# Expert phase: the loads of normalised rows, first-layer weights and second-layer weights split into four pieces each, with new semaphore counts

A Trainium2 kernel in raw Bass, reviewed for correctness before it was run.

## The reference

~~~python
import numpy as np
import jax
import jax.numpy as jnp
def _softmax(x, axis=-1):
    return jax.nn.softmax(x, axis=axis)
def _gelu(x):
    return jax.nn.gelu(x, approximate=True)
def _silu(x):
    return jax.nn.silu(x)
def _sigmoid(x):
    return jax.nn.sigmoid(x)
def _layernorm(x, axis=-1, eps=1e-05):
    m = jnp.mean(x, axis=axis, keepdims=True)
    v = jnp.var(x, axis=axis, keepdims=True)
    return (x - m) / jnp.sqrt(v + eps)
def _scatter_add(tgt, idx, src, axis=0):
    return tgt.at[idx].add(src)
def _segment_sum(src, seg, n):
    return jax.ops.segment_sum(src, seg, n)
kernel_name = 'mk_xattn_ffn_d1_seqx_r2_0ffeea'
def setup_inputs(seed: int=0):
    np.random.seed(seed)
    _w = jnp.asarray
    def _rec_inputs():
        import jax
        import jax.numpy as jnp
        _rk = jax.random.key(seed)
        x = -0.0002928 + 1 * jax.random.normal(jax.random.fold_in(_rk, 1), (4, 1024, 512), jnp.float32)
        _lenS = 1024 - jax.random.randint(jax.random.fold_in(_rk, 7), (4,), 0, max(1, 1024 // 4) + 1, jnp.int32)
        _lenS2 = 1024 - jax.random.randint(jax.random.fold_in(_rk, 8), (4,), 0, max(1, 1024 // 4) + 1, jnp.int32)
        _ctx_1024P = jax.random.normal(jax.random.fold_in(_rk, 11), (4, 16, 512), jnp.float32)
        _ctx_1024c = jax.random.dirichlet(jax.random.fold_in(_rk, 511), 0.3 * jnp.ones((16,), jnp.float32), (4, 1024))
        _ctx_1024t = jnp.einsum('bsk,bkd->bsd', _ctx_1024c, _ctx_1024P)
        _ctx_1024t = _ctx_1024t * jax.lax.rsqrt(jnp.mean(jnp.square(_ctx_1024t)) + 1e-12) * 0.953939
        ctx_1024 = -1.39393e-06 + 0.999914 * (_ctx_1024t + 0.3 * jax.random.normal(jax.random.fold_in(_rk, 611), (4, 1024, 512), jnp.float32))
        return (x, ctx_1024)
    x, ctx_1024 = _rec_inputs()
    def _L0_xattn_setup():
        import jax, jax.numpy as jnp
        import numpy as np
        EMBED_PHI = 512
        EMBED_F = 512
        HIDDEN_F = 512
        N_HEADS = 16
        B, S = (2, 1024)
        key = jax.random.key(seed)
        ks = jax.random.split(key, 9)
        sphi = 1.0 / np.sqrt(EMBED_PHI)
        sf = 1.0 / np.sqrt(EMBED_F)
        sh = 1.0 / np.sqrt(HIDDEN_F)
        return {'q': jax.random.normal(ks[0], (B, S, EMBED_PHI), jnp.float32), 'k': jax.random.normal(ks[1], (B, S, EMBED_PHI), jnp.float32), 'v': jax.random.normal(ks[2], (B, S, EMBED_F), jnp.float32), 'Wq': jax.random.normal(ks[3], (HIDDEN_F, EMBED_PHI), jnp.float32) * sphi, 'Wk': jax.random.normal(ks[4], (HIDDEN_F, EMBED_PHI), jnp.float32) * sphi, 'Wv': jax.random.normal(ks[5], (HIDDEN_F, EMBED_F), jnp.float32) * sf, 'bv': jax.random.normal(ks[6], (HIDDEN_F,), jnp.float32) * sf, 'Wo': jax.random.normal(ks[7], (EMBED_F, HIDDEN_F), jnp.float32) * sh, 'bo': jax.random.normal(ks[8], (EMBED_F,), jnp.float32) * sh}
    _L0_xattn_all = _L0_xattn_setup()
    _L0_xattn_in = {k: v for k, v in _L0_xattn_all.items() if k in ('Wq', 'Wk', 'Wv', 'bv', 'Wo', 'bo')}
    del _L0_xattn_all
    def _L0_ffn_setup():
        import jax, jax.numpy as jnp
        import numpy as np
        DM = 512
        NEXPERTS = 32
        EXPERTSETS = 4
        EXPERTSIZE = 32
        BATCH, SEQ = (4, 1024)
        key = jax.random.key(seed)
        k0, k1, k2, k3 = jax.random.split(key, 4)
        scale = 0.02
        x = jax.random.normal(k0, (BATCH, SEQ, DM), jnp.float32)
        controller = jax.random.normal(k1, (DM, NEXPERTS, EXPERTSETS), jnp.float32) * scale
        f1 = jax.random.normal(k2, (DM, NEXPERTS, EXPERTSETS, EXPERTSIZE), jnp.float32) * scale
        bias = jnp.zeros((NEXPERTS, EXPERTSETS, EXPERTSIZE), jnp.float32)
        f2 = jax.random.normal(k3, (NEXPERTS, EXPERTSETS, EXPERTSIZE, DM), jnp.float32) * scale
        return {'x': x, 'controller': controller, 'f1': f1, 'bias': bias, 'f2': f2}
    _L0_ffn_all = _L0_ffn_setup()
    _L0_ffn_in = {k: v for k, v in _L0_ffn_all.items() if k in ('controller', 'f1', 'bias', 'f2')}
    del _L0_ffn_all
    return {'x': x, 'ctx_1024': ctx_1024, 'L0_xattn_Wq': _L0_xattn_in['Wq'], 'L0_xattn_Wk': _L0_xattn_in['Wk'], 'L0_xattn_Wv': _L0_xattn_in['Wv'], 'L0_xattn_bv': _L0_xattn_in['bv'], 'L0_xattn_Wo': _L0_xattn_in['Wo'], 'L0_xattn_bo': _L0_xattn_in['bo'], 'L0_ffn_controller': _L0_ffn_in['controller'], 'L0_ffn_f1': _L0_ffn_in['f1'], 'L0_ffn_bias': _L0_ffn_in['bias'], 'L0_ffn_f2': _L0_ffn_in['f2']}
def reference(x, ctx_1024, L0_xattn_Wq, L0_xattn_Wk, L0_xattn_Wv, L0_xattn_bv, L0_xattn_Wo, L0_xattn_bo, L0_ffn_controller, L0_ffn_f1, L0_ffn_bias, L0_ffn_f2):
    import jax
    import jax.numpy as jnp
    def _L0_xattn_ref(q, k, v, Wq, Wk, Wv, bv, Wo, bo):
        import jax, jax.numpy as jnp
        import numpy as np
        EMBED_PHI = 512
        EMBED_F = 512
        HIDDEN_F = 512
        N_HEADS = 16
        B, S = (2, 1024)
        Bq, Sq, _ = q.shape
        hd = HIDDEN_F // N_HEADS
        scale = 1.0 / np.sqrt(hd)
        qh = (q @ Wq.T).reshape(Bq, Sq, N_HEADS, hd).transpose(0, 2, 1, 3)
        kh = (k @ Wk.T).reshape(Bq, Sq, N_HEADS, hd).transpose(0, 2, 1, 3)
        vh = (v @ Wv.T + bv).reshape(Bq, Sq, N_HEADS, hd).transpose(0, 2, 1, 3)
        scores = jnp.einsum('bhsd,bhtd->bhst', qh, kh) * scale
        mask = jnp.triu(jnp.ones((Sq, Sq), dtype=bool), k=0).at[0, 0].set(False)
        scores = jnp.where(mask, -jnp.inf, scores)
        probs = jax.nn.softmax(scores, axis=-1)
        out = jnp.einsum('bhst,bhtd->bhsd', probs, vh)
        out = out.transpose(0, 2, 1, 3).reshape(Bq, Sq, HIDDEN_F)
        return out @ Wo.T + bo
    def _L0_ffn_ref(x, controller, f1, bias, f2):
        import jax, jax.numpy as jnp
        import numpy as np
        DM = 512
        NEXPERTS = 32
        EXPERTSETS = 4
        EXPERTSIZE = 32
        BATCH, SEQ = (4, 1024)
        B, L, d = x.shape
        t = controller.shape[1]
        g = L // t
        grouped = x.reshape(B, g, t, d)
        logits = jnp.einsum('bgtd,des->bgtes', grouped, controller)
        tie = jnp.linspace(0.0, 1e-06, t, dtype=logits.dtype).reshape(t, 1, 1)
        logits = logits + tie
        perm = (logits == jnp.max(logits, axis=-3, keepdims=True)).astype(x.dtype)
        perm = jax.lax.stop_gradient(perm)
        dispatched = jnp.einsum('bgtd,bgtes->bgesd', grouped, perm)
        inner = jax.nn.relu(jnp.einsum('bgesd,desf->bgesf', dispatched, f1) + bias)
        intermediate = jnp.einsum('bgesf,esfd->bgesd', inner, f2)
        out = jnp.einsum('bgesd,bgtes->bgtd', intermediate, perm)
        return out.reshape(B, L, d)
    x = x + _L0_xattn_ref(_layernorm(x, axis=-1), ctx_1024, ctx_1024, L0_xattn_Wq, L0_xattn_Wk, L0_xattn_Wv, L0_xattn_bv, L0_xattn_Wo, L0_xattn_bo)
    x = x + _L0_ffn_ref(_layernorm(x, axis=-1), L0_ffn_controller, L0_ffn_f1, L0_ffn_bias, L0_ffn_f2)
    return x
_drawn_inputs = setup_inputs
def setup_inputs(seed=0):
    import zlib
    import numpy as np
    out = dict(_drawn_inputs(seed))
    spreads = {'L0_ffn_bias': (0.0, 0.588)}
    factors = {}
    for name, (base, spread) in spreads.items():
        noise = np.random.default_rng([zlib.crc32(name.encode()), seed]).standard_normal(out[name].shape)
        drawn = base * np.exp(spread * noise) if base else spread * noise
        out[name] = jnp.asarray(drawn.astype(out[name].dtype))
    for name, factor in factors.items():
        out[name] = (out[name] * factor).astype(out[name].dtype)
    return out
~~~

## The kernel before

This version passed the check below.

Parts that the change does not touch are left out, as marked.

~~~python
from contextlib import ExitStack
import concourse.bass as bass
from concourse import mybir
F32 = mybir.dt.float32
F32R = mybir.dt.float32r
BF16 = mybir.dt.bfloat16
ALU = mybir.AluOpType
ACT = mybir.ActivationFunctionType
AX = mybir.AxisListType
P = 128
B, S, D = 4, 1024, 512
H, HD = 16, 32
HG = 4
NG = H // HG
T = B * S
CH = 512
NCH = T // CH
KD = D // P
TT = CH // P
E, ES = 32, 4
NE = E * ES
F = 32
GT = E
NGR = T // GT
E4 = NE // 4
EPS = 1e-5
SCALE = float(HD) ** -0.5
MASKED = -1e30
SLOTS = 3
class Plan:
    pass
def scratch(nc):
    m = Plan()
    m.q_hi = nc.dram_tensor("q_hi", (NG, P, T), F32).ap()
    m.q_lo = nc.dram_tensor("q_lo", (NG, P, T), F32).ap()
    m.k_hi = nc.dram_tensor("k_hi", (NG, P, T), F32).ap()
    m.k_lo = nc.dram_tensor("k_lo", (NG, P, T), F32).ap()
    m.mean_rstd = nc.dram_tensor("mean_rstd_rows", (NCH, TT, 2, P), F32).ap()
    m.v = nc.dram_tensor("v_rows", (T, D), F32).ap()
    m.o = nc.dram_tensor("o_t", (NG, P, T), F32).ap()
    m.pick = nc.dram_tensor("pick_rows", (T // P, NE, P), F32).ap()
    m.x2 = nc.dram_tensor("x_mid", (T, D), F32).ap()
    m.xn = nc.dram_tensor("x_mid_norm", (T, D), F32).ap()
# ... lines 44 to 46 left out
def project_and_attend(nc, a, m):
    NIT = B * NG
    ST = S // P
    R = 3 * HD
    NB = CH // 32
    LOADS = 10 * 16
    STEPS = [(0, 0), (0, 3), (0, 1), (0, 2)] + [(1, j) for j in (4, 0, 5, 1, 6, 2, 7, 3)]
    NS = len(STEPS)
    SPAN = [(max(CH * sh, P * j), CH * (sh + 1) - max(CH * sh, P * j)) for sh, j in STEPS]
    TOGETHER = [CH // w if w <= CH // 2 else 1 for _, w in SPAN]
    UNITS = [HG // n for n in TOGETHER]
    UNIT0 = [sum(UNITS[:k]) for k in range(NS + 1)]
    DIAG = [k for k, (sh, j) in enumerate(STEPS) if P * j >= CH * sh]
    CHUNKS = [(h, i, 0, (i + 1) * P, True) for h in range(HG) for i in range(ST // 2)]
    EARLY = len(CHUNKS)
# ... lines 62 to 65 left out
    NC = len(CHUNKS)
    TRIED = [sum(c[3] for c in CHUNKS[:n] if c[4]) for n in range(NC + 1)]
    GROUPS = [[k, k + 1] for k in range(0, NS, 2)]
    SLOTS_P = 4
    MASK0 = {k: sum(UNITS[i] for i in DIAG[:n]) for n, k in enumerate(DIAG)}
    MASKS = sum(UNITS[k] for k in DIAG)
    FULL = [k for k, (sh, j) in enumerate(STEPS) if P * j < CH * sh]
    JOINS = len(FULL) - 1
    FULL_AFTER = {6: 1, 8: 2, 10: 3}
    FETCH = 4
    INVERSIONS = {1: 1, 3: 0}
    TURN_SLOT = 2
# ... lines 78 to 95 left out
    PER, EARLY_AT = shares()
    TAKES = [PER] * (NIT - 1) + [[0] * len(GROUPS)]
# ... lines 98 to 102 left out
    SPOTS = [(c, at) for c in range(3, NCH - 1) for at in (0, 1, 4, 5, 6, 7, 8, 9, 10, 11)] + [(NCH - 1, at) for at in range(8)]
    assert len(SPOTS) == NC
    OURS = {spot: n for n, spot in enumerate(SPOTS)}
    TURN_AT = SPOTS[EARLY + 1]
    AHEAD = [(k, h) for k in GROUPS[0] for h in range(HG)]
    RINGS = {}
    with ExitStack() as ctx:
        def sb(name, shape, dt):
            return ctx.enter_context(nc.sbuf_tensor(name, shape, dt))
        def put(name, shape, dt, offset):
            return nc.alloc_sbuf_tensor_at(name, shape, dt, offset=offset)
        def sem(name):
            return ctx.enter_context(nc.semaphore(name))
# ... lines 116 to 153 left out
        TILE = KD * CH * 4
# ... lines 155 to 182 left out
        bank = ctx.enter_context(nc.psum_tensor("p2_bank", [P, 8, 512], F32))
        SR, MR = 3, 3
        SB, MX, OB, DB = 0, 3, 6, 7
        VB, FB, KB = 0, 2, 4
# ... lines 187 to 246 left out
        GPC = 12
        APC = 8
        CHAIN = 8
        HALVES = [slice(0, KD // 2), slice(KD // 2, KD)]
# ... lines 251 to 292 left out
        with nc.Block() as block:
            @block.sync
            def _(sp):
# ... lines 296 to 333 left out
                for c in range(NCH):
                    if c + 1 < NCH:
                        sp.wait_ge(chain, c * CHAIN + 1)
                        sp.dma_start(x_in[:], xr[c + 1]).then_inc(x_loaded, 16)
                        if c == 0:
                            sp.wait_ge(piece_lo, 2 * KD)
                        else:
                            sp.wait_ge(c_lo_done, c)
                        sp.dma_start(c_in[:], cr[c + 1]).then_inc(c_loaded, 16)
                    else:
                        sp.wait_ge(chain, c * CHAIN + 1)
                        sp.wait_ge(c_lo_done, c)
                        fetch_k(sp, 1, slice(0, S), loaded[1])
                    if c == 2:
                        first_round()
# ... lines 349 to 354 left out
                    if c + 1 < NCH:
                        sp.dma_start(x_t[:], xt[c + 1]).then_inc(x_t_loaded, 16)
                        moments_out(c + 1)
                    else:
                        fetch_q(sp, 1, 0, loaded[1])
                        fetch_q(sp, 1, 1, loaded[1])
# ... lines 361 to 382 left out
            def _(pool):
# ... lines 384 to 393 left out
                def mask(it, k):
                    e0, m = ident[:, 0:1], TOGETHER[k]
                    for u in range(UNITS[k]):
                        pool.wait_ge(exp_done, it * UNIT0[NS] + UNIT0[k] + u + 1)
                        if STEPS[k][1] == 0:
                            pool.tensor_tensor(pt[:, k % SLOTS_P, u, 0:1], e0, e0, ALU.mult)
                            part = pt[:, k % SLOTS_P, u, 1:P]
                            pool.affine_select(part, part, [[1, P - 1]], ALU.is_ge, 0.0, base=0,
                                               channel_multiplier=-1).then_inc(masked, 1)
                        else:
                            part = pt[:, k % SLOTS_P, u * m:(u + 1) * m, 0:P]
                            pool.affine_select(part, part, [[0, m], [1, P]], ALU.is_ge, 0.0, base=-1,
                                               channel_multiplier=-1).then_inc(masked, 1)
                def join(it, n):
                    if n == 1 and it > 0:
                        pool.wait_ge(step_done, it * NS)
                    for h in range(HG):
                        pool.wait_ge(exp_done, it * UNIT0[NS] + UNIT0[FULL[n]] + h + 1)
                        if n > 1:
                            pool.wait_ge(joined, (it * JOINS + n - 2) * HG + h + 1)
                        first = pt[:, FULL[0] % SLOTS_P, h] if n == 1 else p_sum[:, h]
                        pool.tensor_tensor(p_sum[:, h], first, pt[:, FULL[n] % SLOTS_P, h], ALU.add).then_inc(joined, 1)
                def divide(it, half):
# ... lines 417 to 421 left out
                for it in range(NIT):
                    for k in DIAG:
                        mask(it, k)
                        if k in (4, 8):
                            half = 1 if k == 4 else 0
                            if it - half >= 0:
                                divide(it - half, half)
# ... lines 429 to 432 left out
            def _(dve):
# ... lines 434 to 484 left out
                def maximum(n):
# ... lines 486 to 491 left out
                    dve.wait_ge(mx_filled, n + 1)
                    to = mx_e if c < EARLY else mx_ab[:, int(t0 > 0)]
                    col = h * (ST // 2) + i % (ST // 2)
                    got = bank[:, RINGS["chunk", n][0], 0:w]
                    if diag:
                        scrap = tried[:, TRIED[c]:TRIED[c] + w]
                        if it == 0:
                            scrap = tried0[:, n % 4, 0:w]
                            if n >= 4:
                                dve.wait_ge(mx_read, n - 3)
                        dve.tensor_tensor_reduce(scrap, got, ban0[:] if i == 0 else ban[:, CH - w:CH],
                                                 1.0, -3e38, ALU.add, ALU.max, to[:, col:col + 1]).then_inc(mx_read, 1)
                    else:
                        dve.tensor_reduce(to[:, col:col + 1], got, AX.X, ALU.max).then_inc(mx_read, 1)
                    if c == NC - 1:
# ... lines 507 to 582 left out
            def _(act):
# ... lines 584 to 596 left out
                def take(it, half):
# ... lines 598 to 600 left out
                    act.copy(o_sb[:, half], bank[:, OB]).then_inc(o_read, 1)
                    act.wait_ge(step_done, it * NS + (4 if half == 0 else NS))
                    act.copy(d_sb[:, half], bank[:, DB]).then_inc(o_read, 1)
                def exponential(it, k, u):
# ... lines 605 to 670 left out
            def _(pe):
# ... lines 672 to 690 left out
                def turn(t):
                    it, late = t // 2, t % 2
                    if late:
                        pe.wait_ge(mx_ready, it + 1)
                    else:
                        pe.wait_ge(mx_read, it * NC + EARLY)
                    to = reuse("turn", t)
                    pe.transpose(bank[0:HG * ST // 2, to, 0:P], (mx_l if late else mx_e)[:], ident[:]).then_inc(mx_turned, 1)
                def score(it, k, h):
                    slot, (sh, j), m = it % SLOTS, STEPS[k], TOGETHER[k]
# ... lines 701 to 703 left out
                    if h == 0 and k in (0, 4):
                        pe.wait_ge(m_placed, 16 * (2 * it + (1 if k == 0 else 2)))
                    if n >= SR and h % m == 0:
                        pe.wait_ge(exp_done, n - SR + 1)
# ... lines 708 to 711 left out
                def values(it, k):
# ... lines 713 to 720 left out
                    for h in range(HG):
                        if k in DIAG:
                            pe.wait_ge(masked, it * MASKS + MASK0[k] + h // TOGETHER[k] + 1)
                        else:
                            pe.wait_ge(exp_done, it * UNIT0[NS] + UNIT0[k] + h + 1)
                        mm = pe.matmul(bank[h * HD:(h + 1) * HD, OB, c0:c0 + w], vt[it % SLOTS][:, j, h * HD:(h + 1) * HD],
# ... lines 727 to 732 left out
                def sums(it, k):
                    c0, w = SPAN[k][0] - CH * STEPS[k][0], SPAN[k][1]
                    for h in range(HG):
                        if k == FULL[-1]:
                            pe.wait_ge(joined, (it * JOINS + JOINS - 1) * HG + h + 1)
                        of = p_sum[:, h] if k == FULL[-1] else pt[:, k % SLOTS_P, h, 0:w]
                        mm = pe.matmul(bank[h * HD:(h + 1) * HD, DB, c0:c0 + w], ones[:], of,
                                       start=(k in (0, 4)), stop=(k in (3, NS - 1)),
                                       tile_position=(0, h * HD), skip_group_check=True)
                    mm.then_inc(step_done, 1)
                def full_width(it, g):
                    if g == EARLY_AT and it + 1 < NIT:
                        turn(2 * it + 2)
                    at, nxt = (it, GROUPS[g + 1]) if g + 1 < len(GROUPS) else (it + 1, GROUPS[0]) if it + 1 < NIT else (it, [])
                    ahead = [(k, h) for k in nxt for h in range(HG)]
                    n = BEFORE[it, g]
# ... lines 749 to 773 left out
                def body(c, first, last, spots):
                    if first:
# ... lines 776 to 779 left out
                        pe.wait_ge(w_lo_done, 1)
                    else:
                        pe.wait_ge(c_lo_done, c)
                        for g in range(NG):
# ... lines 784 to 828 left out
def route(nc, a, m, keep):
    NT = T // P
    GQ = P // GT
    CHAIN = 7
    XR = 3
    MID, END = 2, 3
    with ExitStack() as ctx:
        def sb(name, shape, dt):
            return ctx.enter_context(nc.sbuf_tensor(name, shape, dt))
        def sem(name):
            return ctx.enter_context(nc.semaphore(name))
        wo_raw = sb("wo_raw", [P, KD, D], F32)
        wo_hi = sb("wo_hi", [P, KD, D], F32R)
        wo_lo = sb("wo_lo", [P, KD, D], F32R)
        ctl = sb("ctl", [P, KD, NE], F32)
        bo_row = sb("bo_row", [P, D], F32)
        ident = sb("ident3", [P, P], F32)
# ... lines 846 to 863 left out
        bank = ctx.enter_context(nc.psum_tensor("p3_bank", [P, 8, 512], F32))
        A, TB, LB, DB = 0, 2, 4, 6
# ... lines 866 to 889 left out
        f1_early = sem("f1_early")
        f1_src = a.f1.rearrange("(k p) (e f) -> k p (e f)", p=P, f=F)
        o_src = m.o.rearrange("g p (i s) -> i p g s", s=P)
        x_src = a.x.rearrange("b s d -> (b s) d").rearrange("(i p) d -> i p d", p=P)
        x2_dst = m.x2.rearrange("(i p) d -> i p d", p=P)
        xn_dst = m.xn.rearrange("(i p) d -> i p d", p=P)
        with nc.Block() as block:
            @block.sync
            def _(sp):
# ... lines 899 to 907 left out
                def second_quarter(h):
                    n = NT // 2
                    for u in range(XR):
                        sp.wait_ge(xn_stored[u], 16 * len(range(u, (h + 1) * n, XR)))
                    if h == 1:
                        sp.wait_ge(keep.raw_in, 16)
                    sp.dma_start(keep.raw[:, 1, h * n * P:(h + 1) * n * P].rearrange("p (i d) -> p i d", d=P),
                                 m.xn.rearrange("(i p) (k d) -> k p i d", p=P, d=P)[1, :, h * n:(h + 1) * n]).then_inc(keep.raw_in, 16)
                load_o(0)
                load_x(0)
# ... lines 918 to 921 left out
                for i in range(1, XR):
                    load_o(i)
                    load_x(i)
                for s in range(NT + END):
                    if s + XR < NT:
                        load_o(s + XR)
                    if 0 < s <= NT:
                        sp.wait_ge(x2_done, s)
                        sp.dma_start(x2_dst[s - 1], x2[:, (s - 1) % XR]).then_inc(x2_stored[(s - 1) % XR], 16)
                        if s - 1 + XR < NT:
                            load_x(s - 1 + XR)
                    if s >= END:
                        sp.wait_ge(pick_t_done, s - END + 1)
                        sp.dma_start(m.pick[s - END], pick_t[:, (s - END) % XR]).then_inc(pick_stored[(s - END) % XR], 16)
                    if 0 < s <= NT:
                        sp.wait_ge(xn_done, s)
                        sp.dma_start(xn_dst[s - 1], xn[:, (s - 1) % XR]).then_inc(xn_stored[(s - 1) % XR], 16)
                    if s == 1:
                        sp.dma_start(keep.f1[:, 0], f1_src[0]).then_inc(f1_early, 16)
                        sp.dma_start(keep.f1[:, 1], f1_src[1]).then_inc(f1_early, 16)
                        sp.dma_start(keep.bias[:], a.bias_col).then_inc(f1_early, 16)
                    if s == NT * 3 // 4:
                        second_quarter(0)
                second_quarter(1)
                sp.wait_ge(f1_early, 48)
                for u in range(XR):
                    n = len(range(u, NT, XR))
                    sp.wait_ge(x2_stored[u], 16 * n)
                    sp.wait_ge(xn_stored[u], 16 * n)
                    sp.wait_ge(pick_stored[u], 16 * n)
            @block.gpsimd
            def _(pool):
                pool.wait_ge(const_in, 16 * 5)
                for i in range(NT):
                    pool.wait_ge(o_hi_done, i + 1)
                    if i >= XR:
# ... lines 958 to 963 left out
            def _(act):
# ... lines 965 to 972 left out
                o_part(1)
                for s in range(NT + END):
                    mid, end = s - MID, s - END
                    if 0 < s <= NT:
                        act.wait_ge(chain, (s - 1) * CHAIN + 3)
                        act.activation(sd[:], ve[:], ACT.Sqrt).then_inc(sd_done, 1)
                    if 0 <= mid < NT:
                        act.wait_ge(turned, mid + 1)
                        if mid >= 2:
                            act.wait_ge(routed, mid - 1)
                        act.copy(xn_t[:, mid % 2], bank[:, TB + mid % 2]).then_inc(xn_t_done, 1)
                    if 0 < s <= NT:
                        act.wait_ge(xn_done, s)
                        act.copy(keep.x0[:, s - 1], xn[:, (s - 1) % XR, 0:P]).then_inc(x0_done, 1)
                    if s + 2 < NT:
                        o_part(s + 2)
                    if 0 <= end:
                        act.wait_ge(pick_turned, end + 1)
                        act.copy(keep.pick_tok[:, end], bank[:, DB + end % 2, 0:NE]).then_inc(pick_kept, 1)
            @block.vector
            def _(dve):
# ... lines 994 to 1038 left out
                def apply(i):
# ... lines 1040 to 1047 left out
                    dve.tensor_scalar(xn[:, i % XR], x2[:, i % XR], mv[:, 0:1], rstd[:], ALU.subtract,
                                      ALU.mult).then_inc(xn_done, 1)
                for s in range(NT + MID):
                    old = s - MID
                    if s < NT:
                        add_input(s)
                        spread(s)
                    if old >= 0:
                        add_tie(old)
                    if s < NT:
                        moments(s)
                    if old >= 0:
                        find_best(old)
                    if s < NT:
                        variance(s)
                    if old >= 0:
                        choose(old)
                    if s < NT:
                        apply(s)
            @block.tensor
            def _(pe):
                pe.wait_ge(wo_split, 2)
                def project_out(i, ks):
# ... lines 1071 to 1075 left out
                    return mm
                for s in range(NT + END):
                    mid, end = s - MID, s - END
                    if s < NT:
                        pe.wait_ge(o_lo_done, s + 1)
                        if s >= 2:
                            pe.wait_ge(x2_done, s - 1)
                        project_out(s, range(0, KD // 2))
                    if 0 <= mid < NT:
                        pe.wait_ge(xn_done, mid + 1)
                        if mid >= 2:
                            pe.wait_ge(xn_t_done, mid - 1)
                        for k in range(KD):
                            mm = pe.transpose(bank[:, TB + mid % 2, k * P:(k + 1) * P], xn[:, mid % XR, k * P:(k + 1) * P],
                                              ident[:])
                        mm.then_inc(turned, 1)
                    if s < NT:
                        project_out(s, range(KD // 2, KD)).then_inc(attended, 1)
                    if 0 <= end:
                        pe.wait_ge(pick_t_done, end + 1)
                        if end >= 2:
                            pe.wait_ge(pick_kept, end - 1)
                        pe.transpose(bank[:, DB + end % 2, 0:P], pick_t[:, end % XR], ident[:]).then_inc(pick_turned, 1)
                    if 0 <= mid < NT:
                        pe.wait_ge(xn_t_done, mid + 1)
                        if mid >= 2:
                            pe.wait_ge(pick_t_done, mid - 1)
                        for k in range(KD):
                            mm = pe.matmul(bank[:, LB + mid % 2, 0:P], ctl[:, k], xn_t[:, mid % 2, k],
                                           start=(k == 0), stop=(k == KD - 1))
                        mm.then_inc(routed, 1)
def experts(nc, a, m, kept):
    NT = T // P
    GQ = P // GT
    TS = 4
    SETS = NT // TS
    EQ = 4
    NQ = E4 // EQ
    UT = 4
    XR, SR = 3, 4
    HALVES = 2
    DH = D // HALVES
    UNITS = B * HALVES
    CHUNKS = DH // P
    HALF = T // 2
    IDX = NE // 4
    MQ = IDX // 4
    PAIRS = MQ
    RING = 3
    ONCE = 32
    SUM = 2 * RING
    SUMS = [(h * CHUNKS + ch, b * 2 + w) for b in range(B) for h in range(HALVES) for ch in range(CHUNKS) for w in range(2)]
    with ExitStack() as ctx:
        def sb(name, shape, dt):
            return ctx.enter_context(nc.sbuf_tensor(name, shape, dt))
        def sem(name):
            return ctx.enter_context(nc.semaphore(name))
        inner, pick_tok, x0, f1, bias = kept.inner, kept.pick_tok, kept.x0, kept.f1, kept.bias
        raw, raw_in = kept.raw, kept.raw_in
        wide = sb("wide", [P, NE * NGR], F32)
        x2 = sb("x2_in", [P, XR, UT, P], F32)
        o_sum = sb("o_sum", [P, SR, UT, P], F32)
        bank = ctx.enter_context(nc.psum_tensor("p4_bank", [P, 8, 512], F32))
        disp = wide[:].rearrange("p (e g) -> p e g", e=NE)
        y = [wide[:, i * IDX * DH:(i + 1) * IDX * DH].rearrange("p (d i) -> p d i", i=IDX) for i in range(2)]
        y_rows = [nc.alloc_sbuf_tensor_at(f"y_rows{i}", [P, GT // 2, P, 2], F32, offset=at)
                  for i, at in enumerate((kept.raw_at + T * 4, kept.f1_at + NE * F * 4))]
        pick = nc.alloc_sbuf_tensor_at("pick_exp", [P, T // P, NE], F32, offset=kept.pick_at)
        f2 = [t.rearrange("p (e d) -> p e d", d=D)
              for t in (kept.spare[:], x0[:].rearrange("p i d -> p (i d)"), raw[:, 0], f1[:, 0])]
        PIECE = E4 // len(f2)
        f1_in = sem("f1_in")
        gathered = sem("gathered")
        taken_a = sem("taken_a")
        taken_v = sem("taken_v")
        hidden = sem("hidden")
        inner_done = sem("inner_done")
        f2_in = [sem(f"f2_in{i}") for i in range(len(f2))]
        pick_in = sem("pick_in")
        x_in = [sem(f"x4_in{i}") for i in range(XR)]
        stored = [sem(f"out_stored{i}") for i in range(SR)]
        active = sem("inner_active")
        made = sem("y_made")
        kept_y = sem("y_kept")
        turned = sem("y_turned")
        summed = sem("summed")
        sum_kept = sem("sum_kept")
        added = sem("added")
        xn_src = m.xn.rearrange("(i p) (k d) -> k p i d", p=P, d=P)
        f1_src = a.f1.rearrange("(k p) (e f) -> k p (e f)", p=P, f=F)
        x2_src = m.x2.rearrange("(u n p) (c d) -> c u p n d", n=UT, p=P, d=P)
        o_dst = a.out.rearrange("b s d -> (b s) d").rearrange("(u n p) (c d) -> c u p n d", n=UT, p=P, d=P)
        p_src = m.pick.rearrange("i e t -> e i t")
        f2_src = a.f2.rearrange("p (i e) d -> i p e d", e=PIECE)
        with nc.Block() as block:
            @block.sync
            def _(sp):
                def load_rows(k):
                    sp.wait_ge(gathered, (k - 1) * SETS)
                    for h in range(2):
                        tiles = slice(h * NT // 2, (h + 1) * NT // 2)
                        sp.dma_start(raw[:, k % 2, h * HALF:(h + 1) * HALF].rearrange("p (i d) -> p i d", d=P),
                                     xn_src[k, :, tiles]).then_inc(raw_in, 16)
                        sp.wait_ge(raw_in, (k - 1) * 32 + h * 16 + 16)
                def load_f1(k):
                    sp.wait_ge(hidden, (k - 1) * NQ)
                    sp.dma_start(f1[:, k % 2], f1_src[k]).then_inc(f1_in, 16)
                    sp.wait_ge(f1_in, (k - 2) * 16 + 16)
                def load_f2(i):
                    if i == 1:
                        sp.wait_ge(gathered, SETS)
                    elif i == 2:
                        sp.wait_ge(gathered, 3 * SETS)
                    elif i == 3:
                        sp.wait_ge(hidden, (KD - 1) * NQ)
                    sp.dma_start(f2[i], f2_src[i]).then_inc(f2_in[i], 16)
                def load_x(v):
                    if v >= XR:
                        sp.wait_ge(added, v - XR + 1)
                    sp.dma_start(x2[:, v % XR], x2_src[SUMS[v][0], SUMS[v][1]]).then_inc(x_in[v % XR], 16)
                def store(v):
                    sp.wait_ge(added, v + 1)
                    sp.dma_start(o_dst[SUMS[v][0], SUMS[v][1]], o_sum[:, v % SR]).then_inc(stored[v % SR], 16)
                sp.wait_ge(raw_in, 32)
                load_rows(2)
                for v in range(XR):
                    load_x(v)
                load_f2(0)
                load_f1(2)
                load_f2(1)
                load_rows(3)
                load_f1(3)
                load_f2(2)
                load_f2(3)
                sp.wait_ge(gathered, KD * SETS)
                for h in range(4):
                    sp.dma_start(pick[:, h * (NT // 4):(h + 1) * (NT // 4)],
                                 p_src[:, h * (NT // 4):(h + 1) * (NT // 4)]).then_inc(pick_in, 16)
                for v in range(len(SUMS)):
                    store(v)
                    if v + XR < len(SUMS):
                        load_x(v + XR)
                for i in range(SR):
                    sp.wait_ge(stored[i], 16 * (len(SUMS) // SR))
            @block.gpsimd
            def _(pool):
                for v in range(len(SUMS)):
                    pool.wait_ge(x_in[v % XR], 16 * (v // XR + 1))
                    pool.wait_ge(sum_kept, v + 1)
                    pool.tensor_tensor(o_sum[:, v % SR], o_sum[:, v % SR], x2[:, v % XR], ALU.add).then_inc(added, 1)
            def gathered_rows(n, half):
                groups = slice(half * GQ // 2, (half + 1) * GQ // 2)
                return (disp[:, :, n * TS * GQ:(n + 1) * TS * GQ].rearrange("p e (t g) -> p e t g", g=GQ)[:, :, :, groups],
                        bank[:, n % 2 * GQ:(n % 2 + 1) * GQ].rearrange("p g (t e) -> p e t g", t=TS)[:, :, :, groups])
            @block.scalar
            def _(act):
                def activate(n):
                    act.wait_ge(inner_done, (KD - 1) * NQ + n + 1)
                    part = inner[:, n * EQ:(n + 1) * EQ]
                    act.activation(part, part, ACT.Relu).then_inc(active, 1)
                def keep(u, pair):
                    n, mp, qp = u * PAIRS + pair, pair // 2, pair % 2
                    act.wait_ge(made, n + 1)
                    if pair == 0 and u >= 2:
# ... lines 1240 to 1247 left out
                for k in range(KD):
                    for n in range(SETS):
                        act.wait_ge(gathered, k * SETS + n + 1)
                        if k > 0 and n == 0:
                            act.wait_ge(hidden, k * NQ)
# ... lines 1253 to 1268 left out
            def _(dve):
                def add_up(k, n):
                    part = inner[:, n * EQ:(n + 1) * EQ]
                    got = bank[:, n].rearrange("p (e g) -> p e g", e=EQ)
                    dve.wait_ge(hidden, k * NQ + n + 1)
                    if k == 0:
                        dve.tensor_tensor(part, got, bias[:, n * EQ:(n + 1) * EQ].unsqueeze(2).broadcast_to([P, EQ, NGR]),
                                          ALU.add).then_inc(inner_done, 1)
                    else:
                        dve.wait_ge(inner_done, (k - 1) * NQ + n + 1)
                        dve.tensor_tensor(part, got, part, ALU.add).then_inc(inner_done, 1)
                def turn(u, ch):
                    dve.wait_ge(kept_y, (u + 1) * PAIRS)
                    if u > 0:
                        dve.wait_ge(summed, ((u - 1) * CHUNKS + ch) * 2 + 2)
                    for d in range(0, P, ONCE):
                        ins = dve.transpose(y_rows[ch][:, :, d:d + ONCE].rearrange("p a d b -> p d a b"),
                                            y[u % 2][:, ch * P + d:ch * P + d + ONCE])
                    ins.then_inc(turned, 1)
                for k in range(KD):
                    for n in range(SETS):
                        dve.wait_ge(gathered, k * SETS + n + 1)
                        if k > 0 and n == 0:
                            dve.wait_ge(hidden, k * NQ)
                        dve.tensor_copy(*gathered_rows(n, 1)).then_inc(taken_v, 1)
                    for n in range(NQ):
                        add_up(k, n)
                for u in range(UNITS):
                    for ch in range(CHUNKS):
                        turn(u, ch)
            @block.tensor
            def _(pe):
                def gather(k, n):
                    if k > 0:
                        pe.wait_ge(raw_in, (k - 1) * 32 + n // (SETS // 2) * 16 + 16)
                    if n >= 2:
                        pe.wait_ge(taken_a, k * SETS + n - 1)
                        pe.wait_ge(taken_v, k * SETS + n - 1)
                    elif k > 0:
                        pe.wait_ge(inner_done, (k - 1) * NQ + (n + 1) * GQ)
                    for t in range(TS):
                        i = n * TS + t
                        rows = x0[:, i] if k == 0 else raw[:, k % 2, i * P:(i + 1) * P]
                        for g in range(GQ):
                            part = slice(g * GT, (g + 1) * GT)
                            mm = pe.matmul(bank[:, n % 2 * GQ + g, t * NE:(t + 1) * NE], rows[part], pick_tok[part, i],
                                           start=True, stop=True, tile_position=(g * GT, 0))
                    mm.then_inc(gathered, 1)
                def layer_one(k):
                    if k > 1:
                        pe.wait_ge(f1_in, (k - 1) * 16)
                    pe.wait_ge(taken_a, (k + 1) * SETS)
                    pe.wait_ge(taken_v, (k + 1) * SETS)
                    for n in range(NQ):
                        for e in range(EQ):
                            for q in range(4):
                                es = e * IDX + n // 2 * 8 + q // 2 * 4 + n % 2 * 2 + q % 2
                                mm = pe.matmul(bank[q * F:(q + 1) * F, n, e * NGR:(e + 1) * NGR],
                                               f1[:, k % 2, es * F:(es + 1) * F], disp[:, es], start=True, stop=True,
                                               tile_position=(0, q * F), skip_group_check=True)
                        mm.then_inc(hidden, 1)
                def make(u, pair):
                    b, h, mp, qp = u // HALVES, u % HALVES, pair // 2, pair % 2
                    n = u * PAIRS + pair
                    if u == 0:
                        pe.wait_ge(f2_in[mp], 16)
                        pe.wait_ge(active, mp * 2 + 2)
                    if n >= RING:
                        pe.wait_ge(kept_y, n - RING + 1)
                    else:
                        pe.wait_ge(inner_done, (KD - 1) * NQ + n * 2 + 2)
                    for i in range(2):
                        for q in range(qp * 2, qp * 2 + 2):
                            part = slice(q * F, (q + 1) * F)
                            for c in range(4):
                                e = (mp * 2 + i) * 4 + c
                                mm = pe.matmul(bank[c * GT:(c + 1) * GT, n % RING * 2 + q % 2, i * DH:(i + 1) * DH],
                                               inner[part, e, b * GT:(b + 1) * GT], f2[e // PIECE][part, e % PIECE, h * DH:(h + 1) * DH],
                                               start=True, stop=True, tile_position=(q * F, c * GT), skip_group_check=True)
                    mm.then_inc(made, 1)
                def combine(u, ch):
                    for w in range(2):
                        v = (u * CHUNKS + ch) * 2 + w
                        if v == 0:
                            pe.wait_ge(pick_in, 16 * 4)
                            pe.wait_ge(inner_done, KD * NQ)
                        if w == 0:
                            pe.wait_ge(turned, u * CHUNKS + ch + 1)
                        if v >= 2:
                            pe.wait_ge(sum_kept, v - 1)
                        for n in range(UT):
                            i = SUMS[v][1] * UT + n
                            for g in range(GQ):
                                mm = pe.matmul(bank[g * GT:(g + 1) * GT, SUM + v % 2, n * P:(n + 1) * P],
                                               pick[:, i, g * GT:(g + 1) * GT], y_rows[ch][:, ((w * UT + n) * GQ + g) // 2, :, g % 2],
                                               start=True, stop=True, tile_position=(0, g * GT))
                        mm.then_inc(summed, 1)
                for k in range(KD):
                    for n in range(SETS):
                        gather(k, n)
                    layer_one(k)
# ... lines 1370 to 1380 left out
def build(nc, a, m):
    project_and_attend(nc, a, m)
    with ExitStack() as ctx:
        def sb(name, shape, dt):
            return ctx.enter_context(nc.sbuf_tensor(name, shape, dt))
        keep = Plan()
        keep.inner = sb("inner", [P, E4, NGR], F32)
        keep.pick_at = nc.sbuf_base
        keep.pick_tok = sb("pick_tok", [P, T // P, NE], F32)
        keep.x0 = sb("x0", [P, T // P, P], F32)
        keep.spare = sb("f2_first", [P, T], F32)
        keep.f1_at = nc.sbuf_base
        keep.f1 = sb("f1_sb", [P, 2, NE * F], F32)
        keep.bias = sb("bias_sb", [P, E4], F32)
        keep.raw_at = nc.sbuf_base
        keep.raw = sb("raw", [P, 2, T], F32)
        keep.raw_in = ctx.enter_context(nc.semaphore("xn_raw_in"))
        route(nc, a, m, keep)
        experts(nc, a, m, keep)
def layout(**inputs):
# ... lines 1401 to 1409 left out
    out = {
# ... lines 1411 to 1418 left out
        "bo": arr(i["L0_xattn_bo"]),
        "controller": arr(i["L0_ffn_controller"]).reshape(D, NE),
        "f1": arr(i["L0_ffn_f1"]).reshape(D, NE * F),
        "bias_col": arr(arr(i["L0_ffn_bias"]).reshape(4, 4, 2, 2, 2, F).transpose(2, 4, 5, 1, 3, 0)).reshape(P, E4),
        "f2": arr(arr(i["L0_ffn_f2"]).reshape(4, 4, 2, 2, 2, F, D).transpose(2, 4, 5, 1, 3, 0, 6)).reshape(P, E4, D),
        "ident": np.eye(P, dtype=np.float32),
        "mask_st": arr(np.stack([ban.T, ban0.T])),
# ... lines 1426 to 1428 left out
def kernel(**inputs):
# ... lines 1430 to 1434 left out
    for name, x in layout(**inputs).items():
        arrays["in_" + name] = x
        a.__dict__[name] = nc.dram_tensor("in_" + name, x.shape, mybir.dt.from_np(x.dtype), kind="ExternalInput").ap()
    a.out = nc.dram_tensor("out", (B, S, D), F32, kind="ExternalOutput").ap()
# ... lines 1439 to 1442 left out
~~~

## The change

The SP queue of `experts` moves its large transfers in quarters instead of halves or whole blocks. For `raw`, `f1` and `f2` it issues two pieces at once and releases each further piece when an earlier one has counted, so the DMA engines always have a second transfer to work on. The table `RAWS` carries the base count of `raw_in` for each trip, since trip 1 is still loaded in two halves by `route`. The tensor engine can then start gathering a quarter of the rows as soon as it lands, and its waits on `f1_in` and `f2_in` move from 16 to 64 per block.

~~~diff
--- before.py
+++ after.py
@@ -1116,9 +1116,10 @@
     HALVES = 2
     DH = D // HALVES
     UNITS = B * HALVES
     CHUNKS = DH // P
-    HALF = T // 2
+    QT = T // 4
+    RAWS = (0, 0, 32, 96, 160)
     IDX = NE // 4
     MQ = IDX // 4
     PAIRS = MQ
     RING = 3
@@ -1171,25 +1172,35 @@
             @block.sync
             def _(sp):
                 def load_rows(k):
                     sp.wait_ge(gathered, (k - 1) * SETS)
-                    for h in range(2):
-                        tiles = slice(h * NT // 2, (h + 1) * NT // 2)
-                        sp.dma_start(raw[:, k % 2, h * HALF:(h + 1) * HALF].rearrange("p (i d) -> p i d", d=P),
+                    for h in range(4):
+                        tiles = slice(h * NT // 4, (h + 1) * NT // 4)
+                        if h > 1:
+                            sp.wait_ge(raw_in, RAWS[k] + (h - 1) * 16)
+                        sp.dma_start(raw[:, k % 2, h * QT:(h + 1) * QT].rearrange("p (i d) -> p i d", d=P),
                                      xn_src[k, :, tiles]).then_inc(raw_in, 16)
-                        sp.wait_ge(raw_in, (k - 1) * 32 + h * 16 + 16)
+                    sp.wait_ge(raw_in, RAWS[k + 1])
                 def load_f1(k):
                     sp.wait_ge(hidden, (k - 1) * NQ)
-                    sp.dma_start(f1[:, k % 2], f1_src[k]).then_inc(f1_in, 16)
-                    sp.wait_ge(f1_in, (k - 2) * 16 + 16)
+                    for h in range(4):
+                        if h > 1:
+                            sp.wait_ge(f1_in, (k - 2) * 64 + (h - 1) * 16)
+                        part = slice(h * NE * F // 4, (h + 1) * NE * F // 4)
+                        sp.dma_start(f1[:, k % 2, part], f1_src[k, :, part]).then_inc(f1_in, 16)
+                    sp.wait_ge(f1_in, (k - 2) * 64 + 64)
                 def load_f2(i):
                     if i == 1:
                         sp.wait_ge(gathered, SETS)
                     elif i == 2:
                         sp.wait_ge(gathered, 3 * SETS)
                     elif i == 3:
                         sp.wait_ge(hidden, (KD - 1) * NQ)
-                    sp.dma_start(f2[i], f2_src[i]).then_inc(f2_in[i], 16)
+                    for h in range(4):
+                        if h > 1:
+                            sp.wait_ge(f2_in[i], (h - 1) * 16)
+                        part = slice(h * PIECE // 4, (h + 1) * PIECE // 4)
+                        sp.dma_start(f2[i][:, part], f2_src[i][:, part]).then_inc(f2_in[i], 16)
                 def load_x(v):
                     if v >= XR:
                         sp.wait_ge(added, v - XR + 1)
                     sp.dma_start(x2[:, v % XR], x2_src[SUMS[v][0], SUMS[v][1]]).then_inc(x_in[v % XR], 16)
@@ -1299,9 +1310,9 @@
             @block.tensor
             def _(pe):
                 def gather(k, n):
                     if k > 0:
-                        pe.wait_ge(raw_in, (k - 1) * 32 + n // (SETS // 2) * 16 + 16)
+                        pe.wait_ge(raw_in, RAWS[k] + (n // (SETS // 2) * 16 + 16 if k == 1 else n // (SETS // 4) * 16 + 16))
                     if n >= 2:
                         pe.wait_ge(taken_a, k * SETS + n - 1)
                         pe.wait_ge(taken_v, k * SETS + n - 1)
                     elif k > 0:
@@ -1315,9 +1326,9 @@
                                            start=True, stop=True, tile_position=(g * GT, 0))
                     mm.then_inc(gathered, 1)
                 def layer_one(k):
                     if k > 1:
-                        pe.wait_ge(f1_in, (k - 1) * 16)
+                        pe.wait_ge(f1_in, (k - 1) * 64)
                     pe.wait_ge(taken_a, (k + 1) * SETS)
                     pe.wait_ge(taken_v, (k + 1) * SETS)
                     for n in range(NQ):
                         for e in range(EQ):
@@ -1330,9 +1341,9 @@
                 def make(u, pair):
                     b, h, mp, qp = u // HALVES, u % HALVES, pair // 2, pair % 2
                     n = u * PAIRS + pair
                     if u == 0:
-                        pe.wait_ge(f2_in[mp], 16)
+                        pe.wait_ge(f2_in[mp], 64)
                         pe.wait_ge(active, mp * 2 + 2)
                     if n >= RING:
                         pe.wait_ge(kept_y, n - RING + 1)
                     else:
~~~

## The check

The check is the build for the chip, then a run in the instruction-level simulator with its race detector on. The run must end, and the outputs must be finite and agree with the reference within bounds. The ways it can end:

A. it passes
B. a data race: two accesses to the same memory (SBUF, PSUM or DRAM) that nothing orders, a PSUM bank conflict among them
C. a semaphore race: a wait that different increments can meet, or an increment or clear that is not ordered with a wait and can change what the wait sees
D. deadlock or hang: instructions wait on each other for ever, whether the build finds the cycle, the simulator stops, or the run times out
E. NaN or inf turns up in an output or on the way
F. wrong values: finite, but they differ from the reference by more than the check allows
G. a read of memory that was never written or still holds another tile's data, or an access out of bounds
H. the build refuses the kernel: no space, an operand or instruction that the hardware rules do not allow, or a check of the builder such as low-precision accumulation
I. the chip stops the program with an error

## The review, before the run

**Semaphore totals.**
- `raw_in`: `route` adds 32 for k=1. `load_rows(2)` takes it from 32 to 96 and `load_rows(3)` from 96 to 160. `RAWS = (0, 0, 32, 96, 160)` matches.
- `f1_in`: 64 per block. `layer_one` waits `(k - 1) * 64`, giving 64 for k=2 and 128 for k=3.
- `f2_in[i]`: four pieces, and `make` waits 64.

No wait exceeds what is produced, and SP waits on its own DMAs only after issuing them, so no cycle appears.

**Shapes.**
- `QT` is 1024 columns, or 8 tiles of 128. `tiles` also spans NT/4 = 8.
- An `f1` quarter is 1024 columns on both sides.
- PIECE is 8, so an `f2` quarter is 2 experts of 512 on both sides.
- `HALF` is gone and no visible line still uses it.

**Row pieces against gather sets.** A set covers 4 tiles and a piece covers 8. `n // (SETS // 4)` is therefore the right piece index for k ≥ 2. For k=1 the halves formula stays, and `route` still loads halves.

**Reuse of buffers.** The guards on `gathered` and `hidden` before each overwrite of `raw[:, 0]`, `raw[:, 1]`, `f1[:, k % 2]` and `x0` are unchanged. `load_rows` and `load_f1` still end with a wait on the full count, so two blocks never overlap on one semaphore.

**Pieces within one block.** This place deserves the least trust. In `load_rows(2)` `raw_in` stands at 32. Pieces 0 and 1 are issued back to back, because the wait is guarded by `if h > 1`. SP then executes `sp.wait_ge(raw_in, RAWS[k] + (h - 1) * 16)`, which is 48.

Two DMAs are outstanding, each adding 16 to the same semaphore, and nothing orders their completions. Either can bring the count to 48, or a mixture of their engine counts can. The Trainium skill, "DMA: Bandwidth & Descriptors", says completion is not FIFO per issuing engine. It also warns that two in-flight DMAs sharing a semaphore can satisfy the earlier one's wait early.

The tensor engine depends on the same value. For k=2 and n=0, `gather` waits for 32 + 0 + 16 = 48 and then reads columns 0 to 1023 of `raw[:, 0]`. If piece 1 supplies the count, piece 0 may still be landing. For n=2 the wait is 64, by which time piece 2 may also be in flight and able to contribute.

`load_f1` has the same pattern with `(k - 2) * 64 + (h - 1) * 16`, and `load_f2` has it with `(h - 1) * 16`. Their consumers wait for the full 64, so the data there is safe. The intermediate SP waits are still ambiguous.

The old code avoided this everywhere:
- `load_rows` waited after each DMA, before issuing the next.
- `load_f1` waited for its DMA before SP went on.
- `second_quarter` holds its second DMA behind `sp.wait_ge(keep.raw_in, 16)`, although the first was issued a quarter of the phase earlier. That wait can serve only to order the increments.
- Rings use one semaphore per slot (`x_in`, `stored`, `xn_stored`).
- Where several loads share a semaphore (`pick_in`, `f1_early`), the visible wait is for the total.

The change is the first visible place with partial waits over concurrent DMAs. A detector that treats DMA completions as unordered should stop at the first such wait, in `load_rows(2)`. The semaphore finding comes before any data race on `raw`. If the simulator orders DMAs of one queue, the kernel passes, since the values and coverage are right.

**Numerics.** The bytes, the order of matmuls and the accumulation are unchanged.

Chances: A 0.18, B 0.07, C 0.70, D 0.01, E 0.005, F 0.01, G 0.01, H 0.01, I 0.005.

Forecast: C

## The result

The version failed with a semaphore race.

~~~text
SemaphoreRace: SP (I-15642) waits for semaphore $159 xn_raw_in >= 48, which can be met by SP (I-15639) (incremented it to 48) and also by SP (I-15640) (incremented it to 64): on hardware the wait may pass after either.
~~~

## The repair

A later version passed the same check. Against the failing version:

~~~diff
--- before.py
+++ after.py
@@ -1169,43 +1169,38 @@
         p_src = m.pick.rearrange("i e t -> e i t")
         f2_src = a.f2.rearrange("p (i e) d -> i p e d", e=PIECE)
         with nc.Block() as block:
             @block.sync
             def _(sp):
                 def load_rows(k):
                     sp.wait_ge(gathered, (k - 1) * SETS)
                     for h in range(4):
                         tiles = slice(h * NT // 4, (h + 1) * NT // 4)
-                        if h > 1:
-                            sp.wait_ge(raw_in, RAWS[k] + (h - 1) * 16)
                         sp.dma_start(raw[:, k % 2, h * QT:(h + 1) * QT].rearrange("p (i d) -> p i d", d=P),
                                      xn_src[k, :, tiles]).then_inc(raw_in, 16)
-                    sp.wait_ge(raw_in, RAWS[k + 1])
+                        sp.wait_ge(raw_in, RAWS[k] + (h + 1) * 16)
                 def load_f1(k):
                     sp.wait_ge(hidden, (k - 1) * NQ)
-                    for h in range(4):
-                        if h > 1:
-                            sp.wait_ge(f1_in, (k - 2) * 64 + (h - 1) * 16)
-                        part = slice(h * NE * F // 4, (h + 1) * NE * F // 4)
+                    for h in range(2):
+                        part = slice(h * NE * F // 2, (h + 1) * NE * F // 2)
                         sp.dma_start(f1[:, k % 2, part], f1_src[k, :, part]).then_inc(f1_in, 16)
-                    sp.wait_ge(f1_in, (k - 2) * 64 + 64)
+                        sp.wait_ge(f1_in, (k - 2) * 32 + h * 16 + 16)
                 def load_f2(i):
                     if i == 1:
                         sp.wait_ge(gathered, SETS)
                     elif i == 2:
                         sp.wait_ge(gathered, 3 * SETS)
                     elif i == 3:
                         sp.wait_ge(hidden, (KD - 1) * NQ)
-                    for h in range(4):
-                        if h > 1:
-                            sp.wait_ge(f2_in[i], (h - 1) * 16)
-                        part = slice(h * PIECE // 4, (h + 1) * PIECE // 4)
+                    for h in range(2):
+                        part = slice(h * PIECE // 2, (h + 1) * PIECE // 2)
                         sp.dma_start(f2[i][:, part], f2_src[i][:, part]).then_inc(f2_in[i], 16)
+                        sp.wait_ge(f2_in[i], h * 16 + 16)
                 def load_x(v):
                     if v >= XR:
                         sp.wait_ge(added, v - XR + 1)
                     sp.dma_start(x2[:, v % XR], x2_src[SUMS[v][0], SUMS[v][1]]).then_inc(x_in[v % XR], 16)
                 def store(v):
                     sp.wait_ge(added, v + 1)
                     sp.dma_start(o_dst[SUMS[v][0], SUMS[v][1]], o_sum[:, v % SR]).then_inc(stored[v % SR], 16)
                 sp.wait_ge(raw_in, 32)
                 load_rows(2)
@@ -1321,34 +1316,34 @@
                         i = n * TS + t
                         rows = x0[:, i] if k == 0 else raw[:, k % 2, i * P:(i + 1) * P]
                         for g in range(GQ):
                             part = slice(g * GT, (g + 1) * GT)
                             mm = pe.matmul(bank[:, n % 2 * GQ + g, t * NE:(t + 1) * NE], rows[part], pick_tok[part, i],
                                            start=True, stop=True, tile_position=(g * GT, 0))
                     mm.then_inc(gathered, 1)
                 def layer_one(k):
                     if k > 1:
-                        pe.wait_ge(f1_in, (k - 1) * 64)
+                        pe.wait_ge(f1_in, (k - 1) * 32)
                     pe.wait_ge(taken_a, (k + 1) * SETS)
                     pe.wait_ge(taken_v, (k + 1) * SETS)
                     for n in range(NQ):
                         for e in range(EQ):
                             for q in range(4):
                                 es = e * IDX + n // 2 * 8 + q // 2 * 4 + n % 2 * 2 + q % 2
                                 mm = pe.matmul(bank[q * F:(q + 1) * F, n, e * NGR:(e + 1) * NGR],
                                                f1[:, k % 2, es * F:(es + 1) * F], disp[:, es], start=True, stop=True,
                                                tile_position=(0, q * F), skip_group_check=True)
                         mm.then_inc(hidden, 1)
                 def make(u, pair):
                     b, h, mp, qp = u // HALVES, u % HALVES, pair // 2, pair % 2
                     n = u * PAIRS + pair
                     if u == 0:
-                        pe.wait_ge(f2_in[mp], 64)
+                        pe.wait_ge(f2_in[mp], 32)
                         pe.wait_ge(active, mp * 2 + 2)
                     if n >= RING:
                         pe.wait_ge(kept_y, n - RING + 1)
                     else:
                         pe.wait_ge(inner_done, (KD - 1) * NQ + n * 2 + 2)
                     for i in range(2):
                         for q in range(qp * 2, qp * 2 + 2):
                             part = slice(q * F, (q + 1) * F)
                             for c in range(4):
~~~

## Which parts matter

Each of these was run through the same check:

- only the part of the repair at lines 1178 to 1190 (from `if h > 1:`) of the failing version: failed with a semaphore race ("SemaphoreRace: SP (I-15653) waits for semaphore $201 f2_in0 >= 16, which can be met by SP (I-15650) (incremented it to 16) and also by SP (I-15651) (incremented it to 32): on hardware the wait may pass after either.")
- the repair without its part at lines 1198 to 1203 (from `for h in range(4):`) of the failing version: failed with a semaphore race ("SemaphoreRace: SP (I-15653) waits for semaphore $201 f2_in0 >= 16, which can be met by SP (I-15650) (incremented it to 16) and also by SP (I-15651) (incremented it to 32): on hardware the wait may pass after either.")
- the repair without its part at lines 1330 to 1330 (from `pe.wait_ge(f1_in, (k - 1) * 64)`) of the failing version: deadlocked ("DeadlockException: Deadlock detected! / simulate(): machine quiescent with 18 timeline(s) still parked — deadlock: /   core 0 I-15694: parked on SemWait { wait: SyncWait { sync_type: semaphore, id: 219, ant_name: Some("added"), wait_mode: sem_ge_imm, wait_value: Some(1), wait_reg: None }, receive_overhead_ns: 0 }")
- the repair without its part at lines 1345 to 1345 (from `pe.wait_ge(f2_in[mp], 64)`) of the failing version: deadlocked ("DeadlockException: Deadlock detected! / simulate(): machine quiescent with 26 timeline(s) still parked — deadlock: /   core 0 I-15694: parked on SemWait { wait: SyncWait { sync_type: semaphore, id: 219, ant_name: Some("added"), wait_mode: sem_ge_imm, wait_value: Some(1), wait_reg: None }, receive_overhead_ns: 0 }")
- only the part of the repair at lines 1198 to 1203 (from `for h in range(4):`) of the failing version: failed with a semaphore race, as before
- only the part of the repair at lines 1330 to 1330 (from `pe.wait_ge(f1_in, (k - 1) * 64)`) of the failing version: failed with a semaphore race, as before

## Why

**The fault.** `load_rows` issues pieces h=0 and h=1 back to back, because its wait sits under `if h > 1:`. Both pieces end in `.then_inc(raw_in, 16)` on one semaphore, and nothing orders their completions. Before h=2, SP executes `sp.wait_ge(raw_in, RAWS[k] + (h - 1) * 16)`, meant to say that piece 0 has landed.

**The arithmetic.** `route` leaves `raw_in` at 32, and SP confirms this with `sp.wait_ge(raw_in, 32)`. `load_rows(2)` comes next, with RAWS[2] = 32, so at h=2 the wait is 32 + 16 = 48. In `load_rows(3)` the same waits are 112 and 128, so an SP wait for 48 can only be k=2, h=2. Only pieces 0 and 1 have been issued by then. In the simulated order they take the count to 48 and 64. These are I-15639 and I-15640 in the message. Either +16 on top of 32 gives 48, so the wait does not say which piece finished.

**What else depends on it.** In `gather(2, 0)` the tensor engine also waits for 32 + 0 + 16 = 48, then reads the first half of the columns of piece 0. That wait has the same ambiguity; no run reported it separately. The waits inside `load_f1` and `load_f2` repeat the pattern. Their consumers ask for the full 64, so there only SP's pacing was unclear.

**What removes it.** In the repair each loop issues one piece and then waits for the full count so far, for example `sp.wait_ge(raw_in, RAWS[k] + (h + 1) * 16)`. At most one transfer is outstanding per semaphore at each of these waits, so one increment alone can meet it. This is a cure. A value of 48 now means piece 0, and `gather`'s wait becomes sound without being edited. The price is that two pieces of one block no longer overlap.

**What the runs of parts decide.**
- With only lines 1178 to 1190 repaired (`load_rows` and `load_f1`), the check moves on to `f2_in0 >= 16`. That is `load_f2(0)`, whose pieces 0 and 1 were also issued together.
- The full repair without lines 1198 to 1203 stops at the same place, so the `f2` loop was a separate instance needing its own edit.
- With only lines 1198 to 1203 repaired, or only line 1330, the race remains.

**Lines that only keep the counts in step.** The repair cuts `f1` and `f2` into two pieces, so each block now gives 32. Lines 1330 and 1345 follow from that.
- With line 1330 left at `(k - 1) * 64`, `f1_in` ends at 64. `layer_one(2)` can pass once both blocks are in, but `layer_one(3)` asks for 128.
- With line 1345 left at 64, `make(0, 0)` waits on an `f2_in[0]` that stops at 32.

In both, the tensor engine stops before the first `combine`, so no sum is made and `added` stays at 0. SP, further on in its own order, parks on `added >= 1`, which `store(0)` asks for first. That is the wait the tool prints.

**Not settled.** No run isolates the `f1` loop, because lines 1178 to 1190 hold `load_rows` and `load_f1` together. Going from four pieces to two is not shown to be necessary. Four serial pieces with the 64 waits kept should also pass (not run), as should one semaphore per outstanding piece with the consumers' waits changed to match (not run).

## On a chip

It can do harm on a chip. The Trainium skill, "DMA: Bandwidth & Descriptors", reports that when two DMAs in flight share a semaphore, a wait for the earlier one can pass before its data has landed, with stale partitions seen on trn2; by the code, `gather` for k=2 and k=3 could then multiply rows of `raw` that have not arrived. For `f1` and `f2` the consumers wait for the full total, so there only SP's pacing would vary, and no chip run is shown.

## The review in hindsight

The review was right about the letter, the place and the number. The deciding step was to put a value on the semaphore at the new wait: "In `load_rows(2)` `raw_in` stands at 32", then "Two DMAs are outstanding, each adding 16 to the same semaphore, and nothing orders their completions". It did not stop at the totals, which match and would have suggested a pass.

Comparing with the old code also helped. It read the wait in `second_quarter` as one that "can serve only to order the increments", which is the discipline the change dropped and the repair restored.

It separated the harmful consumer, `gather`, from the `f1` and `f2` consumers that wait for the full count. It also said that `load_f2` has the same pattern, which the partial runs confirmed. One detail was off: `gather` with n=0 covers tiles 0 to 3 and so reads columns 0 to 511, and it takes n=0 and n=1 together to read columns 0 to 1023. The forecast does not rest on it.

## What to carry to other kernels

When one transfer is split into pieces that count on one semaphore, check every wait below the total: at that point list the DMAs that may be outstanding and see whether more than one can reach the value. A count that fewer than all of the outstanding transfers on that semaphore can meet does not say which of them has landed. Remedies to weigh are a wait after each piece, a semaphore for each, or a wait for the total alone, with every consumer's wait checked again. Look for every copy of the pattern, since repairing two of the loops here exposed the same race in the third. When the number of pieces changes, change the consumers' counts with it, because a stale count deadlocked the kernel.
